# A change to a kernel

A Trainium2 kernel in raw Bass. Each change is traced through the code before it is run; then its result is given, and at the end why.

## The inputs

From the reference program:

~~~python
kernel_name = 'mk_conv_preact_d2_conv_nchw512_8e5964'
~~~

The reference program's inputs, by name, type and shape:

~~~text
x: float32 [2, 512, 64, 64]
L0_conv_dw_w: float32 [512, 1, 3, 3]
L0_conv_dw_b: float32 [512]
L0_conv_ln_g: float32 [512]
L0_conv_ln_b: float32 [512]
L0_conv_off_w: float32 [512, 288]
L0_conv_off_b: float32 [288]
L0_conv_mask_w: float32 [512, 144]
L0_conv_mask_b: float32 [144]
L0_conv_in_w: float32 [512, 512]
L0_conv_in_b: float32 [512]
L0_conv_out_w: float32 [512, 512]
L0_conv_out_b: float32 [512]
L1_conv_w_main: float32 [256, 512, 3, 3]
L1_conv_w_1x1: float32 [256, 512, 1, 1]
L1_conv_w31: float32 [256, 512, 1, 1]
L1_conv_bn31: float32 [4, 256]
L1_conv_w33: float32 [256, 256, 3, 3]
L1_conv_bn33: float32 [4, 256]
L1_conv_wa1: float32 [256, 512, 1, 1]
L1_conv_bna1: float32 [4, 256]
L1_conv_bna2: float32 [4, 256]
L1_conv_fuse_weight: float32 [4]
L1_conv_c_score: float32 [1024]
~~~

## The kernel

This version passes the check below. Parts that the changes do not touch are left out, as marked.

~~~python
from contextlib import ExitStack
import concourse.bass as bass
from concourse import mybir
ALU = mybir.AluOpType
ACT = mybir.ActivationFunctionType
AX_X = mybir.AxisListType.X
F32 = mybir.dt.float32
I32 = mybir.dt.int32
IMAGES, C, SIDE = 2, 512, 64
PIXELS = SIDE * SIDE
P = 128
CT = C // P
ROWS = 8
PX = ROWS * SIDE
CHUNKS = SIDE // ROWS
PAD = SIDE + 2
MAP = PAD * PAD
GROUPS, POINTS, GC = 16, 9, 32
GP = GROUPS * POINTS
OM = 3 * GP
TILES = PX // P
KG = TILES * GROUPS
REACH = 2.0
NEAR = 5
WIN = 8
CELL = WIN * WIN * GROUPS
MARGIN = WIN // 2
BEFORE = 3
PROWS = SIDE + 7
MID = C // 2
BRANCHES, MT = 4, MID // P
TAPS = 9
NO_ROW = 4096
GN_EPS = LN_EPS = BN_EPS = 1e-5
K_MEAN, K_GROUP, K_EYE, K_BELOW, K_ONE = 0, P, 2 * P, 3 * P, 4 * P
K_IOTA = 5 * P
K_BAND = K_IOTA + 2 * C
K_INDEX = K_BAND + SIDE
K_CX = K_INDEX + 8
K_CY = K_CX + POINTS
K_SHIFT = K_CY + POINTS
K_POWER = K_SHIFT + NEAR
K_COLS = K_POWER + 1
U_MAIN, U_33 = 0, TAPS * CT
U_ONE = U_33 + TAPS * MT
U_AVG = U_ONE + CT
UNITS = U_AVG + CT
GROUPS_W = UNITS // 2
MAIN, ONE, CONV3, AVG = range(BRANCHES)
V_RANK, V_SCALE, V_BIAS, V_TSCALE, V_TBIAS, NV = 0, 1, 2, 3, 4, 5
POW_IMAGE = CHUNKS + 2
class Chain:
    def __init__(self, eng, sem):
        self.eng, self.sem, self.base, self.n = eng, sem, 0, 0
    def did(self, instruction):
        instruction.then_inc(self.sem, 1)
        self.n += 1
    def wait(self, back=0):
        self.eng.wait_ge(self.sem, self.base + self.n - back)
    def enter(self, i, per):
        self.start, self.per = self.base + self.n, per
        self.base, self.n = self.start + i * per, 0
    def leave(self, trips):
        assert self.n == self.per, (self.n, self.per)
        self.base, self.n = self.start + trips * self.per, 0
def conv_preact_program(nc, x, chan, in_w, in_b, wom, bom, out_w, w31, wmain_o, w33_o, w1_o, wa_o,
                        bn, fuse, score, score_col, consts, out):
    with ExitStack() as ctx:
        def sb(name, shape, dt=F32):
            return ctx.enter_context(nc.sbuf_tensor(name, shape, dt))
        def sem(name):
            return ctx.enter_context(nc.semaphore(name))
        def dram(name, shape):
            return nc.dram_tensor(name, shape, F32, kind="Internal").ap()
        proj_d = dram("proj_d", [PROWS, SIDE, C])
# ... lines 76 to 80 left out
        H = sb("H", [P, CT * MAP])
        H4 = H[:, :].rearrange("p (t y x) -> p t y x", t=CT, y=PAD)
        K = sb("K", [P, K_COLS])
        chan_sb = sb("chan_sb", [P, CT, 13])
# ... lines 85 to 97 left out
        farflag = sb("farflag", [P, 1], I32)
        small = sb("small", [P, 2, TILES * GROUPS])
        var = sb("var", [P, TILES])
        REGION = 32400
        R = sb("R", [P, REGION])
        def views(*shapes):
            at, made = 0, []
            for s in shapes:
                n = 1
                for d in s:
                    n *= d
                v = R[:, at:at + n]
                if len(s) > 1:
                    names = "abcdef"[:len(s)]
                    v = v.rearrange(f"p ({' '.join(names)}) -> p {' '.join(names)}",
                                    **{names[i]: s[i] for i in range(len(s))})
                made.append(v)
                at += n
            assert at <= REGION, at
            return made
        mean_w, group_w, eye, below_w, one_w = (K[:, k:k + P] for k in (K_MEAN, K_GROUP, K_EYE, K_BELOW, K_ONE))
        iota = K[:, K_IOTA:K_IOTA + 2 * C]
        band = K[:, K_BAND:K_BAND + SIDE]
        jbias = K[:, K_SHIFT:K_SHIFT + NEAR]
        ps = ctx.enter_context(nc.psum_tensor("ps", [P, 8, 512], F32))
        phase_done = sem("phase_done")
        const_in, score_in, bn_in, small_w_in, main_w_in = (sem(s) for s in ("const_in", "score_in", "bn_in", "small_w_in", "main_w_in"))
        zero_ready, zero_out, border_ready = sem("zero_ready"), sem("zero_out"), sem("border_ready")
        x_in = [sem(f"x_in{t}") for t in range(CT)]
# ... lines 127 to 135 left out
        dw_done, y2_done, stat_ps, musq_done, ln_done, gelu_done = (sem(s) for s in ("dw_done", "y2_done", "stat_ps", "musq_done", "ln_done", "gelu_done"))
        om_ps, om_ready, tent_done, exp_done, cell_ready = (sem(s) for s in ("om_ps", "om_ready", "tent_done", "exp_done", "cell_ready"))
        cell_zero, diag_ready, rstd_ps = sem("cell_zero"), sem("diag_ready"), sem("rstd_ps")
        cell_out, row_ready = sem("cell_out"), sem("row_ready")
        om_out = sem("om_out")
        xp_ps, xp_sb, xp_out = sem("xp_ps"), sem("xp_sb"), sem("xp_out")
        p_in = [sem(f"p_in{k}") for k in range(8)]
        cw_in = [sem(f"cw_in{k}") for k in range(4)]
        w_ready, w_free, s_free = sem("w_ready"), sem("w_free"), sem("s_free")
# ... lines 145 to 148 left out
        x1_out = [sem("x1_out0"), sem("x1_out1")]
# ... lines 150 to 159 left out
        far_sb = [sem(f"far_sb{n}") for n in range(IMAGES)]
        far_dve = [sem(f"far_dve{n}") for n in range(IMAGES)]
        far_out = [sem(f"far_out{n}") for n in range(IMAGES)]
        (wmain_sb, w33_sb, w1_sb, wa_sb, onehot, sc_row, cmp_a, cmp_b, zeros, wstage) = views(
            [2, TAPS * C], [2, TAPS * MID], [2, C], [2, C], [BRANCHES, MT, MID], [2 * C], [2 * C], [2 * C],
            [2 * C], [4, 512])
        (in_w_sb, hc, wom_sb, bom_sb, in_b_sb, y, ge, xp, om, tents, cell, prod, diag) = views(
            [CT, C], [CT, PX], [CT, OM], [OM], [C], [CT, PX], [CT, PX], [TILES, C], [3, POINTS, KG],
            [2, POINTS, NEAR, KG], [2, TILES * CELL], [2, NEAR, NEAR, KG], [PX])
        cell_acc = cell[:, 0, :].rearrange("p (e d f) -> p e d f", e=WIN, d=WIN)
        cell_row = cell[:, 1, :].rearrange("p (k f) -> p k f", k=TILES)
        (p_ring, cw_ring, w_ring, s_buf) = views([8, C], [4, CELL], [2, SIDE, 4, GROUPS], [2, CT, PX])
        (out_w_sb, so_buf, x1_buf) = views([CT, C], [2, CT, PX], [2, CT, PX])
        (f_om, f_tx, f_ty, f_wt, f_tmp, f_x, f_col, f_out, f_pos) = views(
            [3, POINTS, KG], [POINTS, SIDE], [POINTS, SIDE], [SIDE, SIDE], [SIDE, SIDE], [SIDE // 2, GC], [512], [P], [2 * POINTS])
        (T, lw, w31_sb, rbuf, tbuf, vsum, hsum) = views(
            [MT, PAD, PAD], [UNITS, MID], [CT, MID], [4, PX], [4, PX], [ROWS, PAD], [2, PX])
        prep = sb("prep", [P, 400])
        s_col = prep[:, 0:8]
        rank = prep[:, 8:16]
        chosen = prep[:, 16:24]
        place = prep[:, 24:32]
# ... lines 182 to 188 left out
        def led(count):
            return count + 1
        def held(eng, semaphore, value):
            eng.wait_ge(semaphore, value)
            eng.sem_inc(passed, 1)
        def barrier(eng, k):
            eng.drain().then_inc(phase_done, 1)
            eng.wait_ge(phase_done, 5 * k)
        PH_CELLS, PH_SAMPLE, PH_FAR, PH_OUT, PH_L1 = range(5)
        def ph(n, k):
            return 2 + 5 * n + k
        block = ctx.enter_context(nc.Block())
        @block.sync
        def _(sp):
            for semaphore in (*x1_out, xp_out, cell_out, *far_out, om_out):
                sp.sem_inc(semaphore, 1)
            sp.dma_start(K[:, :], consts).then_inc(const_in, 16)
            sp.dma_start(chan_sb[:, :, :], chan).then_inc(const_in, 16)
            sp.dma_start(sc_row, score.partition_broadcast(P)).then_inc(score_in, 16)
            sp.dma_start(s_col, score_col).then_inc(score_in, 16)
            sp.dma_start(bnp, bn).then_inc(bn_in, 16)
            sp.dma_start(fw, fuse.partition_broadcast(P)).then_inc(bn_in, 16)
            def load_x(n):
                for t in range(CT):
                    sp.dma_start(H4[:, t, 1:SIDE + 1, 1:SIDE + 1],
                                 x[n, t * P:(t + 1) * P, :].rearrange("p (y x) -> p y x", y=SIDE)).then_inc(x_in[t], 16)
# ... lines 215 to 231 left out
            for n in range(IMAGES):
                if n:
                    load_x(n)
                sp.dma_start(in_w_sb, in_w.rearrange("(t p) o -> p t o", p=P)).then_inc(l0w_in, 16)
                sp.dma_start(wom_sb, wom.rearrange("(t p) o -> p t o", p=P)).then_inc(l0w_in, 16)
                sp.dma_start(bom_sb, bom.partition_broadcast(P)).then_inc(l0w_in, 16)
                sp.dma_start(in_b_sb[0:1, :], in_b.rearrange("(a c) -> a c", a=1)).then_inc(l0w_in, 16)
                with sp.Fori(0, CHUNKS) as c:
                    cg = c + n * CHUNKS
                    sp.wait_ge(xp_sb, cg * TILES + (TILES + 2))
                    sp.dma_start(proj_d[bass.ds(c * ROWS + BEFORE, ROWS)].rearrange(
                        "(k r) x c -> (r x) k c", r=2), xp).then_inc(xp_out, 16)
                    sp.wait_ge(cell_ready, led(cg + 1))
                    sp.dma_start(om_d[bass.ds(c, 1)].rearrange("a p f -> p (a f)"), om.rearrange("p a q f -> p (a q f)")).then_inc(om_out, 16)
                    sp.wait_ge(row_ready, led(cg + 1))
                    for k in range(TILES):
                        for q in range(WIN):
                            dst = bass.AP(tensor=cell_d.tensor, offset=c * (PX * CELL) + ((k * P + q + 1) * CELL + q * P),
                                          ap=[[WIN * CELL, P // WIN], [CELL, WIN], [1, P]])
                            src = cell_row[q:P - WIN + q + 1:WIN, k, :].rearrange("p (e f) -> p e f", e=WIN)
                            sp.dma_start(dst, src).then_inc(cell_out, 16)
                sp.wait_ge(cell_out, led(16 * WIN * TILES * (n + 1) * CHUNKS))
                sp.wait_ge(xp_out, led(16 * (n + 1) * CHUNKS))
                sp.wait_ge(om_out, led(16 * (n + 1) * CHUNKS))
                barrier(sp, ph(n, PH_CELLS))
                def load_pair(m, slot):
                    sp.dma_start(p_ring[:, slot, :], proj_d[bass.ds(m, 2)].rearrange("y x c -> (y x) c")).then_inc(p_in[slot], 16)
                for m in range(6):
                    load_pair(m, m)
# ... lines 261 to 311 left out
        def _(pool):
            chain = Chain(pool, pool_step)
            pool.memset(zeros, 0.0).then_inc(zero_ready, 1)
            for edge in (H4[:, :, 0, :], H4[:, :, PAD - 1, :], H4[:, :, 1:PAD - 1, 0], H4[:, :, 1:PAD - 1, PAD - 1]):
                pool.memset(edge, 0.0).then_inc(border_ready, 1)
            def inverse_root(v, width, k):
                pool.wait_ge(pow_asked, k)
                pool.tensor_tensor(v, v, K[:, K_POWER:K_POWER + 1].to_broadcast([P, width]), ALU.pow).then_inc(pow_done, 1)
            inverse_root(prep[:, 72:80], 8, 1)
            inverse_root(nscale[:, :], CT, 2)
            barrier(pool, 1)
            for n in range(IMAGES):
                if n:
                    inverse_root(nscale[:, :], CT, POW_IMAGE * n + 2)
                with pool.Fori(0, CHUNKS) as c:
                    inverse_root(var[:, :], TILES, c + (POW_IMAGE * n + 3))
                    held(pool, row_ready, led(c + n * CHUNKS))
                    pool.memset(cell_acc, 0.0).then_inc(cell_zero, 1)
                barrier(pool, ph(n, PH_CELLS))
                barrier(pool, ph(n, PH_SAMPLE))
# ... lines 332 to 338 left out
                def gather(bm, cc, slot):
                    chain.did(pool.tensor_copy(jobidx[:, slot, :], rowidx[:, bm, :, bass.ds(cc, 1)].rearrange("p n a -> p (n a)")))
                    held(pool, pool_step, chain.base + chain.n)
                    pool.indirect_dma_start(
                        out=rbuf[:, slot, :], out_offset=None, in_=mid_d[n],
                        in_offset=bass.IndirectOffsetOnAxis(ap=jobidx[:, slot, 0:1], axis=0),
                        bounds_check=C * CHUNKS - 1, oob_is_err=False).then_inc(res_in[slot], 16)
                def scatter(slot, job):
                    held(pool, job_added, job + 5)
                    pool.indirect_dma_start(
                        out=out, out_offset=bass.IndirectOffsetOnAxis(ap=jobidx[:, slot, n:n + 1], axis=0),
                        in_=rbuf[:, slot, :], in_offset=None,
                        bounds_check=IMAGES * C * CHUNKS - 1, oob_is_err=False).then_inc(res_out[slot], 16)
# ... lines 352 to 357 left out
                    def four_jobs(i, first):
                        quad = i + base // 4
                        for k in range(4):
                            b, m = kinds[k]
                            if not first:
                                held(pool, res_out[k], quad * 16)
                            gather(b * MT + m, ccs(i)[k], k)
                            if k >= 2:
                                scatter(k - 2, quad * 4 + k - 2)
                        scatter(2, quad * 4 + 2)
                        scatter(3, quad * 4 + 3)
# ... lines 369 to 380 left out
        def _(act):
            chain = Chain(act, act_step)
            act.drain().then_inc(xp_sb, 2)
            for semaphore in (row_ready, pool_sb, *s_out):
                act.sem_inc(semaphore, 1)
            act.drain().then_inc(s_free, 4)
            act.drain().then_inc(g_free, 4)
            act.drain().then_inc(x1_copied, 2)
            act.wait_ge(const_in, 32)
            act.wait_ge(score_in, 32)
            act.activation(sig, s_col, ACT.Sigmoid).then_inc(sig_ready, 1)
            for g in range(GROUPS_W):
# ... lines 393 to 396 left out
            def normalise(k):
                act.wait_ge(nrm_ready, k)
                for t in range(2):
                    v = H4[:, t, 1:SIDE + 1, 1:SIDE + 1]
                    act.activation(v, v, ACT.Identity, bias=nbias[:, t:t + 1], scale=nscale[:, t:t + 1]).then_inc(h_act, 1)
            normalise(1)
            barrier(act, 1)
            for n in range(IMAGES):
                if n:
                    normalise(2 * n + 1)
                def head(c, cg):
                    act.wait_ge(dw_done, cg + 1)
                    act.wait_ge(om_ps, led(TILES * cg))
                    act.activation(ge, y, ACT.Square).then_inc(y2_done, 1)
                    act.wait_ge(xp_ps, led(TILES * cg))
                    for t in range(CT):
                        ins = act.activation(hc[:, t, :].rearrange("p (y x) -> p y x", y=ROWS),
                                             H4[:, t, bass.ds(c * ROWS + 1, ROWS), 1:SIDE + 1], ACT.Copy)
                    ins.then_inc(hc_ready, 1)
                    act.wait_ge(stat_ps, cg + 1)
                    act.activation(diag, ps[:, 2, 0:PX], ACT.Square).then_inc(musq_done, 1)
                    for k in range(TILES):
                        act.wait_ge(xp_ps, led(TILES * cg + k + 1))
                        if k == 0:
                            act.wait_ge(xp_out, led(cg * 16))
                        act.activation(xp[:, k, :], ps[:, k % 2, :], ACT.Copy).then_inc(xp_sb, 1)
                    act.wait_ge(ln_done, led(cg + 1))
                    for t in range(CT):
                        act.activation(ge[:, t, :], ge[:, t, :], ACT.Gelu, bias=chan_sb[:, t, 11:12], scale=chan_sb[:, t, 10:11]).then_inc(gelu_done, 1)
                def cells(c, cg, last):
                    act.wait_ge(om_ready, led(cg + 1))
                    act.wait_ge(cell_ready, led(cg))
                    for j in range(NEAR):
                        ins = act.activation(
                            tents.rearrange("p a q j f -> p (a q) j f")[:, :, j, :],
                            om[:, 0:2].rearrange("p a q f -> p (a q) f"),
                            ACT.Abs, bias=jbias[:, j:j + 1])
                        chain.did(ins)
                    chain.wait()
                    act.activation(tents, tents, ACT.Relu, bias=jbias[:, 1:2], scale=-1.0).then_inc(tent_done, 1)
                    act.activation(om[:, 2], om[:, 2], ACT.Exp).then_inc(exp_done, 1)
                    if not last:
                        head(c + 1, cg + 1)
                    act.wait_ge(cell_ready, led(cg + 1))
                    act.wait_ge(cell_out, led(cg * (16 * WIN * TILES)))
                    for k in range(TILES):
                        for h in range(2):
                            dst = cell_row[:, k].rearrange("p (e h t g) -> p e h t g", e=WIN, h=2, g=GROUPS)[:, :, h]
                            src = cell_acc.rearrange("p e (t h) (k g) -> p e t h k g", h=2, g=GROUPS)[:, :, :, h, k]
                            ins = act.activation(dst, src, ACT.Copy)
                    ins.then_inc(row_ready, 1)
# ... lines 448 to 481 left out
                def to_map(prow, g0):
                    with act.Fori(0, CHUNKS // 2) as i:
                        for s in range(2):
                            for m in range(MT):
                                act.wait_ge(g_ps, i * 4 + (g0 + 2 * s + m + 1))
                                sc, bi = prow(m)
                                act.activation(T[:, m, bass.ds((i * 2 + s) * ROWS + 1, ROWS), 1:SIDE + 1],
                                               ps[:, 2 * s + m, :].rearrange("p (y x) -> p y x", y=ROWS),
                                               ACT.Identity, bias=bi, scale=sc).then_inc(g_free, 1)
                to_map(lambda m: (prm[:, AVG, m, V_TSCALE:V_TSCALE + 1], prm[:, AVG, m, V_TBIAS:V_TBIAS + 1]), gbase)
                jbase = n * 64
                def finish(b, m, bank, group, job, slot):
                    act.wait_ge(g_ps, group + 1)
                    act.wait_ge(job_added, job + 1)
                    act.activation(tbuf[:, slot, :], ps[:, bank, :], ACT.Identity, bias=prm[:, b, m, V_BIAS:V_BIAS + 1],
                                   scale=prm[:, b, m, V_SCALE:V_SCALE + 1]).then_inc(g_free, 1)
# ... lines 498 to 516 left out
        def _(pe):
            pe.drain().then_inc(w_free, 2)
            for semaphore in (om_ps, xp_ps, *far_mm):
                pe.sem_inc(semaphore, 1)
            pe.drain().then_inc(o_ps, 2)
            pe.wait_ge(const_in, 32)
            pe.wait_ge(sel_ready, 1)
            pc = ps[:, 6, 0:8].rearrange("p (b o) -> p b o", b=BRANCHES)
            ch = chosen.rearrange("p (b o) -> p b o", b=BRANCHES)
# ... lines 526 to 557 left out
            def group_mean(k):
                pe.wait_ge(ag_ready, k)
                pe.matmul(ps[:, 7, 0:2 * CT], group_w, ag[:, :, :].rearrange("p t v -> p (t v)"), start=True, stop=True).then_inc(gstat_ps, 1)
            group_mean(1)
            barrier(pe, 1)
            for n in range(IMAGES):
                if n:
                    group_mean(2 * n + 1)
                pe.wait_ge(h_act, 2 * (2 * n + 1))
                pe.wait_ge(h_dve, 2 * (2 * n + 1))
                pe.wait_ge(l0w_in, 64 * (n + 1))
                with pe.Fori(0, CHUNKS) as c:
                    cg = c + n * CHUNKS
                    pe.wait_ge(y2_done, cg + 1)
                    pe.wait_ge(ln_done, led(cg))
                    for bank, src in ((2, y), (3, ge)):
                        for t in range(CT):
# ... lines 575 to 577 left out
                    for k in range(TILES):
                        pe.wait_ge(xp_sb, cg * TILES + (k + 1))
                        bank = ps[:, k % 2, :]
                        for t in range(CT):
                            pe.matmul(bank, hc[:, t, k * P:(k + 1) * P], in_w_sb[:, t, :],
                                      start=(t == 0), stop=False)
                        pe.matmul(bank, one_w[0:1, :], in_b_sb[0:1, :], start=False, stop=True).then_inc(xp_ps, 1)
                    pe.wait_ge(diag_ready, cg + 1)
                    pe.matmul(ps[:, 6, 0:PX], one_w, diag, start=True, stop=True).then_inc(rstd_ps, 1)
                    pe.wait_ge(gelu_done, cg * CT + CT)
                    pe.wait_ge(om_ready, led(cg))
                    for k in range(TILES):
                        for t in range(CT):
                            ins = pe.matmul(ps[:, 4 + k, 0:OM], ge[:, t, k * P:(k + 1) * P], wom_sb[:, t, :],
                                            start=(t == 0), stop=(t == CT - 1))
                        ins.then_inc(om_ps, 1)
                barrier(pe, ph(n, PH_CELLS))
                with pe.Fori(0, CHUNKS) as i:
                    for s in range(ROWS):
                        yg = i * ROWS + (n * SIDE + s)
# ... lines 598 to 655 left out
                def products(g0, terms):
                    with pe.Fori(0, CHUNKS // 2) as i:
                        for s in range(2):
                            for m in range(MT):
                                pe.wait_ge(g_free, i * 4 + (g0 + 2 * s + m + 1))
                                row = i * (2 * ROWS) + s * ROWS
                                ts = terms(m)
                                for q, (w, src, t, ky, kx) in enumerate(ts):
                                    ins = pe.matmul(ps[:, 2 * s + m, :], w, src[:, t, bass.ds(row + ky, ROWS), kx:kx + SIDE],
                                                    start=(q == 0), stop=(q == len(ts) - 1))
                                ins.then_inc(g_ps, 1)
# ... lines 667 to 676 left out
        def _(dve):
            chain = Chain(dve, dve_step)
            def step(ins):
                chain.did(ins)
                chain.wait()
            dve.drain().then_inc(w_ready, 4)
            for semaphore in (cell_ready, ln_done, om_ready, *far_cp, *far_sb):
                dve.sem_inc(semaphore, 1)
            dve.drain().then_inc(x1_ready, 2)
            dve.drain().then_inc(x1_counted, 2)
            dve.drain().then_inc(job_added, 4)
            dve.wait_ge(const_in, 32)
            dve.wait_ge(score_in, 32)
            for t in range(8):
                step(dve.tensor_scalar(cmp_a, iota, K[:, K_INDEX + t:K_INDEX + t + 1], None, ALU.is_lt))
                step(dve.scalar_tensor_tensor(out=cmp_b, in0=sc_row, scalar=s_col[:, t:t + 1], in1=cmp_a, op0=ALU.is_equal, op1=ALU.mult))
                step(dve.scalar_tensor_tensor(out=cmp_a, in0=sc_row, scalar=s_col[:, t:t + 1], in1=cmp_b, op0=ALU.is_gt, op1=ALU.add))
                step(dve.tensor_reduce(rank[:, t:t + 1], cmp_a, AX_X, ALU.add))
            dve.tensor_scalar(chosen, rank, float(C), None, ALU.is_lt).then_inc(sel_ready, 1)
            dve.wait_ge(sel_ready, 1)
            dve.wait_ge(place_ready, 1)
            step(dve.tensor_copy(place, ps[:, 6, 0:8]))
            for b in range(BRANCHES):
                for o in range(MT):
                    k = b * MT + o
                    dve.tensor_scalar(onehot[:, b, o, :], iota[:, 0:MID], place[:, k:k + 1], chosen[:, k:k + 1],
                                      ALU.is_equal, ALU.mult).then_inc(onehot_ready, 1)
            dve.wait_ge(bn_in, 32)
            dve.tensor_scalar(bnsc, bnp[:, :, 3, :], BN_EPS, None, ALU.add).then_inc(pow_asked, 1)
            dve.wait_ge(pow_done, 1)
            step(dve.tensor_tensor(bnsc, bnsc, bnp[:, :, 0, :], ALU.mult))
# ... lines 708 to 750 left out
            def norm_x(n):
                for t in range(CT):
                    dve.wait_ge(x_in[t], 16 * (n + 1))
                    for c in range(CHUNKS):
                        ins = dve.bn_stats(stats[:, t, c, :], H4[:, t, 1 + c * ROWS:1 + (c + 1) * ROWS, 1:SIDE + 1])
                step(ins)
                group_norm(2 * n + 1, POW_IMAGE * n + 2)
# ... lines 758 to 760 left out
            for n in range(IMAGES):
                if n:
                    norm_x(n)
                dve.wait_ge(h_dve, 2 * (2 * n + 1))
                dve.wait_ge(h_act, 2 * (2 * n + 1))
                dve.wait_ge(l0w_in, 64 * (n + 1))
                def depthwise(c, ts):
                    for tap in range(TAPS):
                        for t in ts:
                            src = H4[:, t, bass.ds(c * ROWS + tap // 3, ROWS), tap % 3:tap % 3 + SIDE]
                            dst = y[:, t, :].rearrange("p (y x) -> p y x", y=ROWS)
                            w = chan_sb[:, t, tap:tap + 1]
                            if tap == 0:
                                ins = dve.tensor_scalar(dst, src, w, chan_sb[:, t, 9:10], ALU.mult, ALU.add)
                            else:
                                chain.wait(1)
                                ins = dve.scalar_tensor_tensor(out=dst, in0=src, scalar=w, in1=dst, op0=ALU.mult, op1=ALU.add)
                            chain.did(ins)
                diag2, eye2 = diag.rearrange("p (k f) -> p k f", k=TILES), eye.unsqueeze(1).to_broadcast([P, TILES, P])
                def variances(cg):
                    dve.wait_ge(stat_ps, cg + 1)
                    dve.wait_ge(musq_done, cg + 1)
                    step(dve.tensor_tensor(diag, ps[:, 3, 0:PX], diag, ALU.subtract))
                    step(dve.tensor_tensor(diag2, diag2, eye2, ALU.mult))
                    step(dve.tensor_reduce(var[:, :], diag2, AX_X, ALU.add))
                    dve.tensor_scalar(var[:, :], var[:, :], LN_EPS, None, ALU.add).then_inc(pow_asked, 1)
                def centre(cg):
                    dve.wait_ge(pow_done, cg + (2 * n + 3))
                    dve.tensor_tensor(diag2, var[:, :].unsqueeze(2).to_broadcast([P, TILES, P]), eye2, ALU.mult).then_inc(diag_ready, 1)
                    step(dve.tensor_tensor(ge, y, ps[:, 2, 0:PX].unsqueeze(1).to_broadcast([P, CT, PX]), ALU.subtract))
                def normalise_pixels(cg):
                    dve.wait_ge(rstd_ps, cg + 1)
                    dve.tensor_tensor(ge, ge, ps[:, 6, 0:PX].unsqueeze(1).to_broadcast([P, CT, PX]), ALU.mult).then_inc(ln_done, 1)
                def cells(c, cg, last):
                    dve.wait_ge(om_out, led(cg * 16))
                    for k in range(TILES):
                        dve.wait_ge(om_ps, led(cg * TILES + k + 1))
                        chain.did(dve.tensor_tensor(
                            om.rearrange("p a q (k g) -> p (a q) k g", k=TILES)[:, :, k, :],
                            ps[:, 4 + k, 0:OM].rearrange("p (a g) -> p a g", g=GROUPS), bom_sb.rearrange("p (a g) -> p a g", g=GROUPS), ALU.add))
                    chain.wait()
                    logits, by_group = om[:, 2], om[:, 2].rearrange("p q f -> p f q")
                    sm, sr = small[:, 0, :], small[:, 1, :]
                    smb, srb = (v.unsqueeze(1).to_broadcast([P, POINTS, KG]) for v in (sm, sr))
                    step(dve.tensor_reduce(sm, by_group, AX_X, ALU.max))
                    chain.did(dve.tensor_reduce(amax[:, bass.ds(c, 1)], om[:, 0:2].rearrange("p a q f -> p (a q f)"), AX_X, ALU.max, apply_absolute_value=True))
                    dve.tensor_tensor(logits, logits, smb, ALU.subtract).then_inc(om_ready, 1)
                    if not last:
                        depthwise(c + 1, (0, 1))
                        depthwise(c + 1, (2, 3))
                        chain.wait()
                        dve.sem_inc(dw_done, 1)
                    dve.wait_ge(exp_done, cg + 1)
                    step(dve.tensor_reduce(sm, by_group, AX_X, ALU.add))
                    step(dve.reciprocal(sr, sm))
                    step(dve.tensor_tensor(logits, logits, srb, ALU.mult))
                    dve.wait_ge(tent_done, cg + 1)
                    ty = tents[:, 1]
                    step(dve.tensor_tensor(ty, ty, logits.unsqueeze(2).to_broadcast([P, POINTS, NEAR, KG]), ALU.mult))
                    dve.wait_ge(cell_zero, cg + 1)
                    def product(q):
                        tx = tents[:, 0, q].unsqueeze(2).to_broadcast([P, NEAR, NEAR, KG])
                        u = tents[:, 1, q].unsqueeze(1).to_broadcast([P, NEAR, NEAR, KG])
                        chain.did(dve.tensor_tensor(prod[:, q % 2], tx, u, ALU.mult))
                    def sum_into(q):
                        gx, gy = q // 3, q % 3
                        acc = cell_acc[:, gx:gx + NEAR, gy:gy + NEAR, :]
                        return dve.tensor_tensor(acc, acc, prod[:, q % 2], ALU.add)
                    product(0)
                    for q in range(POINTS):
                        if not last and q == 4:
                            variances(cg + 1)
                        if not last and q == 5:
                            centre(cg + 1)
                        if not last and q == 6:
                            normalise_pixels(cg + 1)
                        if q + 1 < POINTS:
                            if q:
                                chain.wait()
                            product(q + 1)
                            chain.wait(1)
                            chain.did(sum_into(q))
                        else:
                            chain.wait()
                            sum_into(q).then_inc(cell_ready, 1)
                depthwise(0, (0, 1))
                depthwise(0, (2, 3))
                chain.wait()
                dve.sem_inc(dw_done, 1)
                variances(n * CHUNKS)
                centre(n * CHUNKS)
                normalise_pixels(n * CHUNKS)
                STEPS = 36 + TILES + 2 + 3 + 1 + POINTS + POINTS - 1 + 3 + 1
                with dve.Fori(0, CHUNKS - 1) as c:
                    chain.enter(c, STEPS)
                    cells(c, c + n * CHUNKS, False)
# ... lines 857 to 878 left out
                with dve.If(flag > 0):
                    fc = Chain(dve, far_dve[n])
                    def fstep(ins):
                        fc.did(ins)
                        fc.wait()
                    INNER = 2 * 5 + 1 + 2 * POINTS - 1
# ... lines 885 to 894 left out
                                def istep(ins):
                                    inner.did(ins)
                                    inner.wait()
                                io = iota[:, 0:SIDE].unsqueeze(1).to_broadcast([P, POINTS, SIDE])
                                def table(a):
                                    return f_om[:, a, :, bass.ds(k * GROUPS + g, 1)].to_broadcast([P, POINTS, SIDE])
# ... lines 901 to 945 left out
                def add_residual(slot, quad, ready, count):
                    dve.wait_ge(ready, count)
                    dve.wait_ge(res_in[slot], quad * 16 + 16)
                    dve.tensor_tensor(rbuf[:, slot, :], rbuf[:, slot, :], tbuf[:, slot, :], ALU.add).then_inc(job_added, 1)
# ... lines 950 to 970 left out
                            add_residual(k, i + (n * 16 + first), g_free, i * 4 + (n * 80 + group + k + 5))
                barrier(dve, ph(n, PH_L1))
def _constant_table(np):
    k = np.zeros((P, K_COLS), np.float32)
    p = np.arange(P)
    k[:, K_MEAN:K_MEAN + P] = 1.0 / C
    k[:, K_GROUP:K_GROUP + P] = (p[:, None] // GROUPS == p[None, :] // GROUPS) / float(C // 32)
    k[:, K_EYE:K_EYE + P] = np.eye(P)
    k[:, K_BELOW:K_BELOW + P] = p[:, None] < p[None, :]
    k[:, K_ONE:K_ONE + P] = 1.0
    k[:, K_IOTA:K_IOTA + 2 * C] = np.arange(2 * C)
    x = p % SIDE
    k[:, K_BAND:K_BAND + SIDE] = np.abs(x[:, None] - np.arange(SIDE)[None, :]) <= 3
    k[:, K_INDEX:K_INDEX + 8] = np.arange(8)[None, :] * P + p[:, None]
    q = np.arange(POINTS)
    k[:, K_CX:K_CX + POINTS] = x[:, None] + (q // 3 - 1)[None, :]
    k[:, K_CY:K_CY + POINTS] = (p // SIDE)[:, None] + (q % 3 - 1)[None, :]
    k[:, K_SHIFT:K_SHIFT + NEAR] = 2 - np.arange(NEAR)
    k[:, K_POWER] = -0.5
    return k
def kernel(**inputs):
# ... lines 992 to 995 left out
    def tiles(v):
        return v.reshape(CT, P, -1).transpose(1, 0, 2)
    off = a["L0_conv_off_w"].reshape(C, GROUPS, POINTS, 2)
    off_b = a["L0_conv_off_b"].reshape(GROUPS, POINTS, 2)
    def by_point(v):
        return v.swapaxes(-1, -2).reshape(*v.shape[:-2], GP)
    def taps_first(w):
        return w.reshape(w.shape[0], w.shape[1], TAPS).transpose(0, 2, 1).reshape(w.shape[0], -1)
# ... lines 1004 to 1028 left out
    for name, v in arrays.items():
        feeds[f"in_{name}"] = np.ascontiguousarray(v)
        args.append(nc.dram_tensor(f"in_{name}", v.shape, mybir.dt.from_np(v.dtype), kind="ExternalInput").ap())
    out = nc.dram_tensor("out_0", [IMAGES * C * CHUNKS, PX], F32, kind="ExternalOutput").ap()
# ... lines 1033 to 1036 left out
~~~

## The check

Each version is built for the chip and then run in the instruction-level simulator with its race detector on. The run must end, and the outputs must be finite and agree with the reference within bounds. A version can fail by a data race, a semaphore race, a deadlock, NaN or inf, wrong values, a read of memory that it has not written, or a refusal by the build. The simulator fills memory that was never written with NaN and refuses most reads of bytes that still belong to an earlier tile.

## Change 1, to the kernel above

~~~diff
--- before.py
+++ after.py
@@ -30,17 +30,19 @@
 MID = C // 2
 BRANCHES, MT = 4, MID // P
 TAPS = 9
+DW_PE = 2
 NO_ROW = 4096
 GN_EPS = LN_EPS = BN_EPS = 1e-5
 K_MEAN, K_GROUP, K_EYE, K_BELOW, K_ONE = 0, P, 2 * P, 3 * P, 4 * P
 K_IOTA = 5 * P
-K_BAND = K_IOTA + 2 * C
+K_BAND = K_IOTA + SIDE
 K_INDEX = K_BAND + SIDE
 K_CX = K_INDEX + 8
 K_CY = K_CX + POINTS
 K_SHIFT = K_CY + POINTS
 K_POWER = K_SHIFT + NEAR
 K_COLS = K_POWER + 1
+K_LONG = K_COLS
 U_MAIN, U_33 = 0, TAPS * CT
 U_ONE = U_33 + TAPS * MT
 U_AVG = U_ONE + CT
@@ -98,7 +100,7 @@
         farflag = sb("farflag", [P, 1], I32)
         small = sb("small", [P, 2, TILES * GROUPS])
         var = sb("var", [P, TILES])
-        REGION = 32400
+        REGION = 33590
         R = sb("R", [P, REGION])
         def views(*shapes):
             at, made = 0, []
@@ -116,10 +118,13 @@
             assert at <= REGION, at
             return made
         mean_w, group_w, eye, below_w, one_w = (K[:, k:k + P] for k in (K_MEAN, K_GROUP, K_EYE, K_BELOW, K_ONE))
-        iota = K[:, K_IOTA:K_IOTA + 2 * C]
+        iota = K[:, K_IOTA:K_IOTA + SIDE]
         band = K[:, K_BAND:K_BAND + SIDE]
         jbias = K[:, K_SHIFT:K_SHIFT + NEAR]
         ps = ctx.enter_context(nc.psum_tensor("ps", [P, 8, 512], F32))
+        DW_BANKS = (3, 0)
+        def om_bank(k):
+            return ps[:, 4 + k, 0:OM]
         phase_done = sem("phase_done")
         const_in, score_in, bn_in, small_w_in, main_w_in = (sem(s) for s in ("const_in", "score_in", "bn_in", "small_w_in", "main_w_in"))
         zero_ready, zero_out, border_ready = sem("zero_ready"), sem("zero_out"), sem("border_ready")
@@ -136,9 +141,10 @@
         dw_done, y2_done, stat_ps, musq_done, ln_done, gelu_done = (sem(s) for s in ("dw_done", "y2_done", "stat_ps", "musq_done", "ln_done", "gelu_done"))
         om_ps, om_ready, tent_done, exp_done, cell_ready = (sem(s) for s in ("om_ps", "om_ready", "tent_done", "exp_done", "cell_ready"))
         cell_zero, diag_ready, rstd_ps = sem("cell_zero"), sem("diag_ready"), sem("rstd_ps")
+        dwd_ready, dw_ps, dw_sb = sem("dwd_ready"), sem("dw_ps"), sem("dw_sb")
         cell_out, row_ready = sem("cell_out"), sem("row_ready")
         om_out = sem("om_out")
-        xp_ps, xp_sb, xp_out = sem("xp_ps"), sem("xp_sb"), sem("xp_out")
+        xp_ps, xp_sb, xp_out = sem("xp_ps"), sem("xp_sb"), [sem("xp_out0"), sem("xp_out1")]
         p_in = [sem(f"p_in{k}") for k in range(8)]
         cw_in = [sem(f"cw_in{k}") for k in range(4)]
         w_ready, w_free, s_free = sem("w_ready"), sem("w_free"), sem("s_free")
@@ -160,12 +166,12 @@
         far_sb = [sem(f"far_sb{n}") for n in range(IMAGES)]
         far_dve = [sem(f"far_dve{n}") for n in range(IMAGES)]
         far_out = [sem(f"far_out{n}") for n in range(IMAGES)]
-        (wmain_sb, w33_sb, w1_sb, wa_sb, onehot, sc_row, cmp_a, cmp_b, zeros, wstage) = views(
+        (wmain_sb, w33_sb, w1_sb, wa_sb, onehot, sc_row, cmp_a, cmp_b, zeros, wstage, long_iota, prep) = views(
             [2, TAPS * C], [2, TAPS * MID], [2, C], [2, C], [BRANCHES, MT, MID], [2 * C], [2 * C], [2 * C],
-            [2 * C], [4, 512])
-        (in_w_sb, hc, wom_sb, bom_sb, in_b_sb, y, ge, xp, om, tents, cell, prod, diag) = views(
-            [CT, C], [CT, PX], [CT, OM], [OM], [C], [CT, PX], [CT, PX], [TILES, C], [3, POINTS, KG],
-            [2, POINTS, NEAR, KG], [2, TILES * CELL], [2, NEAR, NEAR, KG], [PX])
+            [2 * C], [4, 512], [2 * C], [400])
+        (in_w_sb, hc, wom_sb, bom_sb, in_b_sb, y, ge, xp, om, tents, cell, prod, diag, dwd) = views(
+            [CT, C], [CT, PX], [CT, OM], [OM], [C], [CT, PX], [CT, PX], [2, C], [3, POINTS, KG],
+            [2, POINTS, NEAR, KG], [2, TILES * CELL], [2, NEAR, NEAR, KG], [PX], [DW_PE, TAPS, P])
         cell_acc = cell[:, 0, :].rearrange("p (e d f) -> p e d f", e=WIN, d=WIN)
         cell_row = cell[:, 1, :].rearrange("p (k f) -> p k f", k=TILES)
         (p_ring, cw_ring, w_ring, s_buf) = views([8, C], [4, CELL], [2, SIDE, 4, GROUPS], [2, CT, PX])
@@ -174,7 +180,6 @@
             [3, POINTS, KG], [POINTS, SIDE], [POINTS, SIDE], [SIDE, SIDE], [SIDE, SIDE], [SIDE // 2, GC], [512], [P], [2 * POINTS])
         (T, lw, w31_sb, rbuf, tbuf, vsum, hsum) = views(
             [MT, PAD, PAD], [UNITS, MID], [CT, MID], [4, PX], [4, PX], [ROWS, PAD], [2, PX])
-        prep = sb("prep", [P, 400])
         s_col = prep[:, 0:8]
         rank = prep[:, 8:16]
         chosen = prep[:, 16:24]
@@ -200,9 +205,10 @@
         block = ctx.enter_context(nc.Block())
         @block.sync
         def _(sp):
-            for semaphore in (*x1_out, xp_out, cell_out, *far_out, om_out):
+            for semaphore in (*x1_out, *xp_out, cell_out, *far_out, om_out):
                 sp.sem_inc(semaphore, 1)
-            sp.dma_start(K[:, :], consts).then_inc(const_in, 16)
+            sp.dma_start(K[:, :], consts[:, 0:K_COLS]).then_inc(const_in, 16)
+            sp.dma_start(long_iota, consts[:, K_LONG:K_LONG + 2 * C]).then_inc(const_in, 16)
             sp.dma_start(chan_sb[:, :, :], chan).then_inc(const_in, 16)
             sp.dma_start(sc_row, score.partition_broadcast(P)).then_inc(score_in, 16)
             sp.dma_start(s_col, score_col).then_inc(score_in, 16)
@@ -236,11 +242,12 @@
                 sp.dma_start(wom_sb, wom.rearrange("(t p) o -> p t o", p=P)).then_inc(l0w_in, 16)
                 sp.dma_start(bom_sb, bom.partition_broadcast(P)).then_inc(l0w_in, 16)
                 sp.dma_start(in_b_sb[0:1, :], in_b.rearrange("(a c) -> a c", a=1)).then_inc(l0w_in, 16)
-                with sp.Fori(0, CHUNKS) as c:
-                    cg = c + n * CHUNKS
-                    sp.wait_ge(xp_sb, cg * TILES + (TILES + 2))
-                    sp.dma_start(proj_d[bass.ds(c * ROWS + BEFORE, ROWS)].rearrange(
-                        "(k r) x c -> (r x) k c", r=2), xp).then_inc(xp_out, 16)
+                def store_projection(c, cg):
+                    for k in range(TILES):
+                        sp.wait_ge(xp_sb, cg * TILES + (k + 1 + 2))
+                        sp.dma_start(proj_d[bass.ds(c * ROWS + (BEFORE + 2 * k), 2)].rearrange("r x c -> (r x) c"),
+                                     xp[:, k % 2, :]).then_inc(xp_out[k % 2], 16)
+                def store_cells(c, cg):
                     sp.wait_ge(cell_ready, led(cg + 1))
                     sp.dma_start(om_d[bass.ds(c, 1)].rearrange("a p f -> p (a f)"), om.rearrange("p a q f -> p (a q f)")).then_inc(om_out, 16)
                     sp.wait_ge(row_ready, led(cg + 1))
@@ -250,8 +257,14 @@
                                           ap=[[WIN * CELL, P // WIN], [CELL, WIN], [1, P]])
                             src = cell_row[q:P - WIN + q + 1:WIN, k, :].rearrange("p (e f) -> p e f", e=WIN)
                             sp.dma_start(dst, src).then_inc(cell_out, 16)
+                store_projection(0, n * CHUNKS)
+                with sp.Fori(0, CHUNKS - 1) as c:
+                    store_projection(c + 1, c + (n * CHUNKS + 1))
+                    store_cells(c, c + n * CHUNKS)
+                store_cells(CHUNKS - 1, n * CHUNKS + CHUNKS - 1)
                 sp.wait_ge(cell_out, led(16 * WIN * TILES * (n + 1) * CHUNKS))
-                sp.wait_ge(xp_out, led(16 * (n + 1) * CHUNKS))
+                for par in range(2):
+                    sp.wait_ge(xp_out[par], led(16 * (n + 1) * CHUNKS * TILES // 2))
                 sp.wait_ge(om_out, led(16 * (n + 1) * CHUNKS))
                 barrier(sp, ph(n, PH_CELLS))
                 def load_pair(m, slot):
@@ -317,12 +330,17 @@
             def inverse_root(v, width, k):
                 pool.wait_ge(pow_asked, k)
                 pool.tensor_tensor(v, v, K[:, K_POWER:K_POWER + 1].to_broadcast([P, width]), ALU.pow).then_inc(pow_done, 1)
+            pool.wait_ge(const_in, 48)
             inverse_root(prep[:, 72:80], 8, 1)
             inverse_root(nscale[:, :], CT, 2)
             barrier(pool, 1)
             for n in range(IMAGES):
                 if n:
                     inverse_root(nscale[:, :], CT, POW_IMAGE * n + 2)
+                for t in range(DW_PE):
+                    for tap in range(TAPS):
+                        ins = pool.tensor_scalar(dwd[:, t, tap, :], eye, chan_sb[:, t, tap:tap + 1], None, ALU.mult)
+                ins.then_inc(dwd_ready, 1)
                 with pool.Fori(0, CHUNKS) as c:
                     inverse_root(var[:, :], TILES, c + (POW_IMAGE * n + 3))
                     held(pool, row_ready, led(c + n * CHUNKS))
@@ -386,7 +404,7 @@
             act.drain().then_inc(s_free, 4)
             act.drain().then_inc(g_free, 4)
             act.drain().then_inc(x1_copied, 2)
-            act.wait_ge(const_in, 32)
+            act.wait_ge(const_in, 48)
             act.wait_ge(score_in, 32)
             act.activation(sig, s_col, ACT.Sigmoid).then_inc(sig_ready, 1)
             for g in range(GROUPS_W):
@@ -405,6 +423,11 @@
                 if n:
                     normalise(2 * n + 1)
                 def head(c, cg):
+                    act.wait_ge(ln_done, led(cg))
+                    for t in range(DW_PE):
+                        act.wait_ge(dw_ps, cg * DW_PE + (t + 1))
+                        act.activation(y[:, t, :], ps[:, DW_BANKS[t], :], ACT.Identity, bias=chan_sb[:, t, 9:10]).then_inc(dw_sb, 1)
+                    act.wait_ge(dw_sb, cg * DW_PE + DW_PE)
                     act.wait_ge(dw_done, cg + 1)
                     act.wait_ge(om_ps, led(TILES * cg))
                     act.activation(ge, y, ACT.Square).then_inc(y2_done, 1)
@@ -417,9 +440,8 @@
                     act.activation(diag, ps[:, 2, 0:PX], ACT.Square).then_inc(musq_done, 1)
                     for k in range(TILES):
                         act.wait_ge(xp_ps, led(TILES * cg + k + 1))
-                        if k == 0:
-                            act.wait_ge(xp_out, led(cg * 16))
-                        act.activation(xp[:, k, :], ps[:, k % 2, :], ACT.Copy).then_inc(xp_sb, 1)
+                        act.wait_ge(xp_out[k % 2], led(cg * (16 * TILES // 2) + 16 * (k // 2)))
+                        act.activation(xp[:, k % 2, :], ps[:, k % 2, :], ACT.Copy).then_inc(xp_sb, 1)
                     act.wait_ge(ln_done, led(cg + 1))
                     for t in range(CT):
                         act.activation(ge[:, t, :], ge[:, t, :], ACT.Gelu, bias=chan_sb[:, t, 11:12], scale=chan_sb[:, t, 10:11]).then_inc(gelu_done, 1)
@@ -519,7 +541,7 @@
             for semaphore in (om_ps, xp_ps, *far_mm):
                 pe.sem_inc(semaphore, 1)
             pe.drain().then_inc(o_ps, 2)
-            pe.wait_ge(const_in, 32)
+            pe.wait_ge(const_in, 48)
             pe.wait_ge(sel_ready, 1)
             pc = ps[:, 6, 0:8].rearrange("p (b o) -> p b o", b=BRANCHES)
             ch = chosen.rearrange("p (b o) -> p b o", b=BRANCHES)
@@ -566,8 +588,16 @@
                 pe.wait_ge(h_act, 2 * (2 * n + 1))
                 pe.wait_ge(h_dve, 2 * (2 * n + 1))
                 pe.wait_ge(l0w_in, 64 * (n + 1))
-                with pe.Fori(0, CHUNKS) as c:
-                    cg = c + n * CHUNKS
+                pe.wait_ge(dwd_ready, n + 1)
+                def depthwise(c, t):
+                    for tap in range(TAPS):
+                        ins = pe.matmul(ps[:, DW_BANKS[t], :], dwd[:, t, tap, :],
+                                        H4[:, t, bass.ds(c * ROWS + tap // 3, ROWS), tap % 3:tap % 3 + SIDE],
+                                        start=(tap == 0), stop=(tap == TAPS - 1))
+                    ins.then_inc(dw_ps, 1)
+                for t in range(DW_PE):
+                    depthwise(0, t)
+                def cells(c, cg, last):
                     pe.wait_ge(y2_done, cg + 1)
                     pe.wait_ge(ln_done, led(cg))
                     for bank, src in ((2, y), (3, ge)):
@@ -584,13 +614,20 @@
                         pe.matmul(bank, one_w[0:1, :], in_b_sb[0:1, :], start=False, stop=True).then_inc(xp_ps, 1)
                     pe.wait_ge(diag_ready, cg + 1)
                     pe.matmul(ps[:, 6, 0:PX], one_w, diag, start=True, stop=True).then_inc(rstd_ps, 1)
+                    if not last:
+                        depthwise(c + 1, 0)
                     pe.wait_ge(gelu_done, cg * CT + CT)
                     pe.wait_ge(om_ready, led(cg))
                     for k in range(TILES):
                         for t in range(CT):
-                            ins = pe.matmul(ps[:, 4 + k, 0:OM], ge[:, t, k * P:(k + 1) * P], wom_sb[:, t, :],
+                            ins = pe.matmul(om_bank(k), ge[:, t, k * P:(k + 1) * P], wom_sb[:, t, :],
                                             start=(t == 0), stop=(t == CT - 1))
                         ins.then_inc(om_ps, 1)
+                    if not last:
+                        depthwise(c + 1, 1)
+                with pe.Fori(0, CHUNKS - 1) as c:
+                    cells(c, c + n * CHUNKS, False)
+                cells(CHUNKS - 1, n * CHUNKS + CHUNKS - 1, True)
                 barrier(pe, ph(n, PH_CELLS))
                 with pe.Fori(0, CHUNKS) as i:
                     for s in range(ROWS):
@@ -685,10 +722,10 @@
             dve.drain().then_inc(x1_ready, 2)
             dve.drain().then_inc(x1_counted, 2)
             dve.drain().then_inc(job_added, 4)
-            dve.wait_ge(const_in, 32)
+            dve.wait_ge(const_in, 48)
             dve.wait_ge(score_in, 32)
             for t in range(8):
-                step(dve.tensor_scalar(cmp_a, iota, K[:, K_INDEX + t:K_INDEX + t + 1], None, ALU.is_lt))
+                step(dve.tensor_scalar(cmp_a, long_iota, K[:, K_INDEX + t:K_INDEX + t + 1], None, ALU.is_lt))
                 step(dve.scalar_tensor_tensor(out=cmp_b, in0=sc_row, scalar=s_col[:, t:t + 1], in1=cmp_a, op0=ALU.is_equal, op1=ALU.mult))
                 step(dve.scalar_tensor_tensor(out=cmp_a, in0=sc_row, scalar=s_col[:, t:t + 1], in1=cmp_b, op0=ALU.is_gt, op1=ALU.add))
                 step(dve.tensor_reduce(rank[:, t:t + 1], cmp_a, AX_X, ALU.add))
@@ -699,7 +736,7 @@
             for b in range(BRANCHES):
                 for o in range(MT):
                     k = b * MT + o
-                    dve.tensor_scalar(onehot[:, b, o, :], iota[:, 0:MID], place[:, k:k + 1], chosen[:, k:k + 1],
+                    dve.tensor_scalar(onehot[:, b, o, :], long_iota[:, 0:MID], place[:, k:k + 1], chosen[:, k:k + 1],
                                       ALU.is_equal, ALU.mult).then_inc(onehot_ready, 1)
             dve.wait_ge(bn_in, 32)
             dve.tensor_scalar(bnsc, bnp[:, :, 3, :], BN_EPS, None, ALU.add).then_inc(pow_asked, 1)
@@ -764,16 +801,16 @@
                 dve.wait_ge(h_dve, 2 * (2 * n + 1))
                 dve.wait_ge(h_act, 2 * (2 * n + 1))
                 dve.wait_ge(l0w_in, 64 * (n + 1))
-                def depthwise(c, ts):
+                def depthwise(c):
                     for tap in range(TAPS):
-                        for t in ts:
+                        for t in range(DW_PE, CT):
                             src = H4[:, t, bass.ds(c * ROWS + tap // 3, ROWS), tap % 3:tap % 3 + SIDE]
                             dst = y[:, t, :].rearrange("p (y x) -> p y x", y=ROWS)
                             w = chan_sb[:, t, tap:tap + 1]
                             if tap == 0:
                                 ins = dve.tensor_scalar(dst, src, w, chan_sb[:, t, 9:10], ALU.mult, ALU.add)
                             else:
-                                chain.wait(1)
+                                chain.wait(CT - DW_PE - 1)
                                 ins = dve.scalar_tensor_tensor(out=dst, in0=src, scalar=w, in1=dst, op0=ALU.mult, op1=ALU.add)
                             chain.did(ins)
                 diag2, eye2 = diag.rearrange("p (k f) -> p k f", k=TILES), eye.unsqueeze(1).to_broadcast([P, TILES, P])
@@ -797,7 +834,7 @@
                         dve.wait_ge(om_ps, led(cg * TILES + k + 1))
                         chain.did(dve.tensor_tensor(
                             om.rearrange("p a q (k g) -> p (a q) k g", k=TILES)[:, :, k, :],
-                            ps[:, 4 + k, 0:OM].rearrange("p (a g) -> p a g", g=GROUPS), bom_sb.rearrange("p (a g) -> p a g", g=GROUPS), ALU.add))
+                            om_bank(k).rearrange("p (a g) -> p a g", g=GROUPS), bom_sb.rearrange("p (a g) -> p a g", g=GROUPS), ALU.add))
                     chain.wait()
                     logits, by_group = om[:, 2], om[:, 2].rearrange("p q f -> p f q")
                     sm, sr = small[:, 0, :], small[:, 1, :]
@@ -806,8 +843,7 @@
                     chain.did(dve.tensor_reduce(amax[:, bass.ds(c, 1)], om[:, 0:2].rearrange("p a q f -> p (a q f)"), AX_X, ALU.max, apply_absolute_value=True))
                     dve.tensor_tensor(logits, logits, smb, ALU.subtract).then_inc(om_ready, 1)
                     if not last:
-                        depthwise(c + 1, (0, 1))
-                        depthwise(c + 1, (2, 3))
+                        depthwise(c + 1)
                         chain.wait()
                         dve.sem_inc(dw_done, 1)
                     dve.wait_ge(exp_done, cg + 1)
@@ -843,14 +879,13 @@
                         else:
                             chain.wait()
                             sum_into(q).then_inc(cell_ready, 1)
-                depthwise(0, (0, 1))
-                depthwise(0, (2, 3))
+                depthwise(0)
                 chain.wait()
                 dve.sem_inc(dw_done, 1)
                 variances(n * CHUNKS)
                 centre(n * CHUNKS)
                 normalise_pixels(n * CHUNKS)
-                STEPS = 36 + TILES + 2 + 3 + 1 + POINTS + POINTS - 1 + 3 + 1
+                STEPS = TAPS * (CT - DW_PE) + TILES + 2 + 3 + 1 + POINTS + POINTS - 1 + 3 + 1
                 with dve.Fori(0, CHUNKS - 1) as c:
                     chain.enter(c, STEPS)
                     cells(c, c + n * CHUNKS, False)
@@ -971,14 +1006,15 @@
                             add_residual(k, i + (n * 16 + first), g_free, i * 4 + (n * 80 + group + k + 5))
                 barrier(dve, ph(n, PH_L1))
 def _constant_table(np):
-    k = np.zeros((P, K_COLS), np.float32)
+    k = np.zeros((P, K_LONG + 2 * C), np.float32)
     p = np.arange(P)
     k[:, K_MEAN:K_MEAN + P] = 1.0 / C
     k[:, K_GROUP:K_GROUP + P] = (p[:, None] // GROUPS == p[None, :] // GROUPS) / float(C // 32)
     k[:, K_EYE:K_EYE + P] = np.eye(P)
     k[:, K_BELOW:K_BELOW + P] = p[:, None] < p[None, :]
     k[:, K_ONE:K_ONE + P] = 1.0
-    k[:, K_IOTA:K_IOTA + 2 * C] = np.arange(2 * C)
+    k[:, K_IOTA:K_IOTA + SIDE] = np.arange(SIDE)
+    k[:, K_LONG:K_LONG + 2 * C] = np.arange(2 * C)
     x = p % SIDE
     k[:, K_BAND:K_BAND + SIDE] = np.abs(x[:, None] - np.arange(SIDE)[None, :]) <= 3
     k[:, K_INDEX:K_INDEX + 8] = np.arange(8)[None, :] * P + p[:, None]
~~~

### Trace

1. The diff, in order.
- Constants: `DW_PE = 2`. `iota` in `K` shrinks to 64 columns, and a 1024-column ramp sits in the constant table after `K_COLS`, at `K_LONG`.
- `REGION` goes from 32400 to 33590.
- `DW_BANKS = (3, 0)` and `om_bank`, which names the same banks as before.
- Semaphores `dwd_ready`, `dw_ps`, `dw_sb` are added, and `xp_out` becomes two.
- Views: `long_iota` and `prep` move into the first view, `xp` drops from 4 slots to 2, `dwd` joins the layer-0 view, and the separate `prep` tensor goes.
- SP: one more constant load, per-tile projection stores, and projection c+1 stored before cells c.
- Pool: a `const_in` wait and 18 `tensor_scalar` writes of `dwd` per image.
- ACT: `const_in` 48, two evacuations into `y[:, 0:2]`, per-slot `xp_out` waits.
- PE: diagonal matmuls for channel tiles 0 and 1, and the chunk loop peeled to 7+1.
- DVE: `const_in` 48, `long_iota`, depthwise only on tiles 2 and 3, `STEPS` adjusted.
- Host table: the new layout.

2. Space. The layer-0 view sums to 2048+2048+1728+432+512+2048+2048+1024+1728+5760+8192+3200+512 = 31280, and `dwd` adds 2·9·128 = 2304, giving 33584 ≤ 33590. The first view is 24064+1024+400 = 25488. `K` goes from 1760 to 800 columns. Net floats per partition: +1190 −400 −960 = −170, so SBUF use falls by 680 bytes. The build's space check is no tighter than before.

3. Aliases in `R`. `dwd` occupies 31280..33584. The L1 view sums to 8712+15872+1024+2048+2048+528+1024 = 31256, and the p_ring view to 20480, so no printed view of another phase covers `dwd`. `prep` occupies 25088..25488, inside `cell` (19376..27568). Does anything read `prep` after barrier 1? The printed slices `s_col`, `rank`, `chosen`, `place` and `prep[:, 72:80]` are all consumed before `barrier(pool, 1)` and its peers. The lines defining `sig`, `bnp`, `fw` and possibly `prm` are left out. If `prm` lived in `prep`, `cell_row` would destroy it before `prm[:, AVG, ...]` is read in L1. The printed lines do not show that, so it stays a residual risk.

4. Constants. Three DMAs raise `const_in` to 48, and ACT, PE, DVE and Pool each wait for 48, so no partial count is relied on. `K` is filled from `consts[:, 0:K_COLS]` and `long_iota` from the next 1024 columns, which `_constant_table` fills with `np.arange(2 * C)`. The rank loop and the `onehot` loop now read `long_iota`. The far path reads `iota[:, 0:SIDE]`, exactly the 64 that remain. Both ramps are written before their printed reads.

5. `dwd`. Pool writes `eye * chan_sb[:, t, tap]`, all operands in SBUF, and both sources come under `const_in` 48. The last of the 18 raises `dwd_ready`; PE waits `n + 1`. Each Q7 core runs its own 16 partitions of successive instructions in sequence, and the Trainium skill has an instruction complete when all eight cores are done, so the last completion covers the other 17. For image 1 the rewrite follows the end-of-image barrier, after PE's image-0 reads.

6. The diagonal matmul: `dwd[:, t, tap, :]` is K=128, M=128; the moving operand is 8×64 = 512 columns of `H4`; the output is one full fp32 bank. `start=(tap == 0)` and `stop` at tap 8 frame one group. `products` uses the same operand form. The result is w·x per channel, and the bias arrives at evacuation through `chan_sb[:, t, 9:10]`. PE has waited `h_act` and `h_dve`, and border zeros precede barrier 1.

7. `dw_ps` counts. Chunk 0 gives 1 and 2. In `cells(c)`, `depthwise(c + 1, 0)` gives 2(c+1)+1 and the second 2(c+1)+2. For c=3, chunk 4 gets 9 and 10; ACT waits `cg * DW_PE + (t + 1)` = 9, 10. The last is c=6, giving 15 and 16, and image 1 starts at cg=8 with 17. The counts agree.

8. Bank 3. Can the new group overwrite the mean of squares before DVE reads it? `depthwise(c + 1, 0)` follows `pe.wait_ge(diag_ready, cg + 1)`. That increment comes from `centre`, after `variances` read `ps[:, 3, 0:PX]` under `step`. In the other direction, the statistics matmuls wait `y2_done` cg+1, raised by the Square that follows ACT's wait on `dw_sb`, so both evacuations are complete. Ordered both ways.

9. Bank 0. Projection tiles 0 and 2 use it. `depthwise(c + 1, 1)` comes after `gelu_done` cg·4+4; those Gelu instructions follow all four copies on ACT, which is strict FIFO. The next projection into bank 0 comes after the next `y2_done`, so ACT has evacuated tile 1. Its own `xp_sb` wait for k=0, 4cg+1, means 4cg−1 copies and covers the earlier tile 2. No concurrent access to bank 0.

10. `y`. ACT overwrites tiles 0 and 1 in `head(c+1)`. The readers of chunk c were PE (ACT waited `stat_ps` in the previous head), ACT's own Square (before that), and DVE `centre` (covered by `ln_done` led(cg)). DVE later reads ACT's tiles only after `stat_ps`, which descends from `y2_done` and so from the `dw_sb` wait. The two writers use separate tiles.

11. `xp` slots. Copy k waits `xp_out[k % 2]` ≥ 1 + 32cg + 16(k//2). For cg=0: 1, 1, 17, 17. For cg=1: 33, 33, 49, 49. Each slot has one store in flight, since SP issues the next only after `xp_sb` shows the next copy. So a value of 17 cannot be made from parts of two stores. The end wait 1+256(n+1) equals 8 chunks × 2 stores × 16. The rows written are 3+8c+2k and the next, the same as the old `(k r)` layout; the last is row 66, below 71.

12. Deadlock? In `head(c+1)` ACT needs stores of tiles 0 and 1 of chunk c+1 before copying tiles 2 and 3. SP issues `store_projection(c + 1)` before `store_cells(c)`, so they do not sit behind ACT's later row copy. Does that head need `store_cells(c)`? DVE `cells(c)` waits `om_out` led(16cg), satisfied by store c−1; ACT waits `cell_out` for c−1 only after the head. Pool's memset waits on row c−1. `dw_ps` for c+1 needs om matmuls of c, which need `gelu_done` of c and `om_ready` led(cg), both earlier. Every edge points backwards.

13. DVE chain. Depthwise now has 18 steps, and `STEPS` uses `TAPS * (CT - DW_PE)` = 18. `chain.wait(1)` covers the op two back, the same tile's previous tap. `dw_done` still follows a full `chain.wait()`. The `leave` assertion closes on the same difference, 36 to 18.

14. Peeling: PE and SP run c = 0..6 and then 7, with integer indices at the ends as DVE's `depthwise(0)` has. ACT calls `head` for the same chunks.

15. Weighing: no fault found in printed lines. The riskiest new access is PE's write of bank 0 after the projections, closed by `pe.wait_ge(gelu_done, cg * CT + CT)`. What remains is whether a hidden slice of `prep` outlives barrier 1, or a hidden operand rule. The forecast is a pass.

Verdict before the run: it passes the check (chance of passing: 84 in 100).

### Result

The version passed the check.

## Why change 1 passed

A near version deadlocked:

~~~text
DeadlockException: Deadlock detected!
simulate(): machine quiescent with 7 timeline(s) still parked — deadlock:
  Core 0: ACT waits for SP, SP waits for ACT.
  The program has branches, so an instruction said to be still to come may never run.
  Core 0: ACT is stuck at I-2387 (Activation, kernel.py:439): xp_out0 (Sem160) is 33 and must be >= 49. SP I-176 (DMACopy, kernel.py:249) adds 16 on each pass of its loop, and SP is stuck in that loop at I-10738; 3 more instructions would add to it.
[cut]
~~~

From that version to this one:

~~~diff
--- before.py
+++ after.py
@@ -243,10 +243,10 @@
                 sp.dma_start(bom_sb, bom.partition_broadcast(P)).then_inc(l0w_in, 16)
                 sp.dma_start(in_b_sb[0:1, :], in_b.rearrange("(a c) -> a c", a=1)).then_inc(l0w_in, 16)
-                with sp.Fori(0, CHUNKS) as c:
-                    cg = c + n * CHUNKS
+                def store_projection(c, cg):
                     for k in range(TILES):
                         sp.wait_ge(xp_sb, cg * TILES + (k + 1 + 2))
                         sp.dma_start(proj_d[bass.ds(c * ROWS + (BEFORE + 2 * k), 2)].rearrange("r x c -> (r x) c"),
                                      xp[:, k % 2, :]).then_inc(xp_out[k % 2], 16)
+                def store_cells(c, cg):
                     sp.wait_ge(cell_ready, led(cg + 1))
                     sp.dma_start(om_d[bass.ds(c, 1)].rearrange("a p f -> p (a f)"), om.rearrange("p a q f -> p (a q f)")).then_inc(om_out, 16)
@@ -258,4 +258,9 @@
                             src = cell_row[q:P - WIN + q + 1:WIN, k, :].rearrange("p (e f) -> p e f", e=WIN)
                             sp.dma_start(dst, src).then_inc(cell_out, 16)
+                store_projection(0, n * CHUNKS)
+                with sp.Fori(0, CHUNKS - 1) as c:
+                    store_projection(c + 1, c + (n * CHUNKS + 1))
+                    store_cells(c, c + n * CHUNKS)
+                store_cells(CHUNKS - 1, n * CHUNKS + CHUNKS - 1)
                 sp.wait_ge(cell_out, led(16 * WIN * TILES * (n + 1) * CHUNKS))
                 for par in range(2):
~~~

The place most likely to break is the `xp` ring, cut from four slots to two. Inside `head(c + 1)`, ACT copies tiles 0 and 1, then tile 2 waits `xp_out[k % 2]` for 1 + 32cg + 16. At cg = 1, k = 2 that is 49, so the store of chunk 1's own tile 0 must land first. ACT runs `head(c + 1)` before the row copy that raises `row_ready` for chunk c.

In the near version one SP loop stored projection c and then waited for cells c, so chunk 1's tile 0 store stood behind `sp.wait_ge(row_ready, led(cg + 1))` of chunk 0. ACT waited for that store and SP for ACT. The message gives `xp_out0` 33, needed 49, and "ACT waits for SP, SP waits for ACT". SP's I-10738 is not named; the `row_ready` wait is likely.

The passing lines break the cycle: `store_projection(c + 1, c + (n * CHUNKS + 1))` precedes `store_cells(c, c + n * CHUNKS)`, with projection 0 stored before the loop. In the starting kernel, four slots and a wait on earlier chunks' stores alone, `led(cg * 16)`, avoided it.

The rule, read from the code and confirmed by the message: an in-order issuer must not place a store behind a signal whose producer first needs that store.

The trace in hindsight. The forecast was right. Step 12 decided it: it names the same-chunk dependency and the SP order that satisfies it, the exact lines the near version lacked. Step 11's 17 for cg = 0 and 49 for cg = 1, tile 2, agree with the message's "must be >= 49". Step 15 names bank 0 as the riskiest access; the near version's run points to the SP order instead. Step 3 left open left-out slices of `prep`; the pass shows that no such overlap spoiled the checked result. No run shown tests the bank orders of steps 8 and 9 on a chip (not run).

To carry over. When a ring is cut below one chunk's tile count, find the wait that now needs a store from the same chunk, and check that the in-order queue issuing that store is not first waiting on something the blocked engine signals later.
